# A change to a kernel

A Trainium2 kernel in Tile for eight cores. Each change is traced through the code before it is run; then its result is given, and at the end why.

## The inputs

From the reference program:

~~~python
kernel_name = 'mk_vit_tower_d1_tok_img4096_r4_6351e1'
~~~

The reference program's inputs, by name, type and shape, before any split over the cores:

~~~text
x: bfloat16 [32, 128, 64, 2]
L0_tok_log_dt: bfloat16 [128]
L0_tok_B: bfloat16 [128, 64, 2]
L0_tok_inv_A_real: bfloat16 [128, 64]
L0_tok_A_imag: bfloat16 [128, 64]
L0_attn_weight: bfloat16 [1024, 1024]
L0_attn_bias: bfloat16 [1024]
L0_ffn_W: bfloat16 [1024, 1024]
L0_ffn_b: bfloat16 [1024]
L0_ffn_A: bfloat16 [4, 8, 1024]
L0_ffn_Bm: bfloat16 [4, 1024, 8]
L0_ffn_Wr: bfloat16 [4, 1024]
~~~

## The kernel

This version passes the check below.

~~~python
import math
import numpy as np
from concourse import bass, mybir
from concourse.kernels.custom_comms.operand import get_peer_info
from concourse.libnrt import PhysicalAddress, logical_to_physical_core_id
F32 = mybir.dt.float32
BF = mybir.dt.bfloat16
ACT = mybir.ActivationFunctionType
ALU = mybir.AluOpType
MAGIC = 12582912.0
TWO_PI = 2.0 * math.pi * (1.0 - 5e-7)
EPS = 1e-5
PIECES = (((0, 4), (4, 8)),) * 2 + (((0, 2), (2, 4), (4, 6), (6, 8)),) * 2
STORES = (((0, 8),), ((0, 4), (4, 8)), ((0, 4), (4, 6), (6, 8)), ((0, 2), (2, 4), (4, 6), (6, 8)))
NT = 4
def input_shard_spec():
    c = ("core_a", "core_b", "hbm")
    return {
        "x": (None, c, None, None),
        "L0_tok_log_dt": (c,),
        "L0_tok_B": (c, None, None),
        "L0_tok_inv_A_real": (c, None),
        "L0_tok_A_imag": (c, None),
        "L0_attn_weight": (c, None),
        "L0_ffn_W": (c, None),
        "L0_ffn_b": (c,),
        "L0_ffn_Bm": (None, c, None),
    }
NA, NB = 16, 24
NL = NA + NB
GROUPS = ((0, 4), (4, 4), (8, 8))
def _constants():
    import ml_dtypes
    sgn = np.zeros((128, 5), np.float32)
    sgn[:, 0] = np.where(np.arange(128) % 2 == 0, 1.0, -1.0)
    sgn[:, 1:5] = [-2.0, 2.0, 2.0, -2.0]
    b = np.zeros((128, 256), np.float32)
    b[:, 0:128] = np.eye(128)
    for m in range(64):
        b[2 * m + 1, 128 + 2 * m] = 1.0
        b[2 * m, 128 + 2 * m + 1] = -1.0
    return sgn, b.astype(ml_dtypes.bfloat16)
def kernel(tc, ins, outs):
    nc = tc.nc
    out = outs[0]
    ks_, kb_ = _constants()
    table_s = nc.inline_tensor(ks_, name="s4d_signs")
    table_b = nc.inline_tensor(kb_, name="s4d_consts_bf16")
    from contextlib import ExitStack
    ENG = mybir.EngineType
    X = mybir.AxisListType.X
    with ExitStack() as es:
        pool = es.enter_context(tc.sbuf_pool(name="sb", bufs=1))
        work = es.enter_context(tc.sbuf_pool(name="work", bufs=2))
        ps_mm = es.enter_context(tc.psum_pool(name="ps_mm", bufs=3))
        ps_tr = es.enter_context(tc.psum_pool(name="ps_tr", bufs=2))
        ps_st = es.enter_context(tc.psum_pool(name="ps_st", bufs=2))
        ps_mi = es.enter_context(tc.psum_pool(name="ps_mi", bufs=1))
        es.enter_context(tc.manual_schedule(engines={ENG.PE, ENG.Activation, ENG.DVE, ENG.Pool, ENG.SP}))
        w1n = pool.tile([128, 1024], BF, name="w1n")
        w2n = pool.tile([128, 1024], BF, name="w2n")
        w1t = pool.tile([128, 4, 256], BF, name="w1t")
        w2t = [pool.tile([128, 512], BF, name="w2t0"), pool.tile([128, 640], BF, name="w2t1")]
        W1 = [pool.tile([128, 8, 256], BF, name=f"W1_{i}") for i in range(4)]
        W2 = [pool.tile([128, 8, 512], BF, name="W2_0"), pool.tile([128, 8, 640], BF, name="W2_1")]
        gat = [pool.tile([128, 8, 1024], BF, name=f"gat{t}") for t in range(NT)]
        kon = pool.tile([128, 16, NL], F32, name="kon")
        id16 = pool.tile([16, 16], F32, name="id16")
        sgn = pool.tile([128, 5], F32, name="sgn")
        nat0 = pool.tile([128, 128], F32, name="nat0")
        lags = pool.tile([128, NA + NB], F32, name="lags")
        kob = pool.tile([128, 256], BF, name="kob")
        ldt = pool.tile([16, 1], BF, name="ldt")
        iar = pool.tile([16, 64], BF, name="iar")
        aim = pool.tile([16, 64], BF, name="aim")
        bin_ = pool.tile([16, 128], BF, name="bin_")
        xin = pool.tile([32, 16, 128], BF, name="xin")
        acat = pool.tile([36, 1024], BF, name="acat")
        bmn = pool.tile([128, 33], BF, name="bmn")
        b1 = pool.tile([128, 1024], BF, name="b1")
        nc.sync.dma_start(out=ldt[:], in_=ins["L0_tok_log_dt"][:].unsqueeze(1))
        nc.sync.dma_start(out=iar[:], in_=ins["L0_tok_inv_A_real"][:, :])
        nc.sync.dma_start(out=aim[:], in_=ins["L0_tok_A_imag"][:, :])
        nc.sync.dma_start(out=w1n[:], in_=ins["L0_attn_weight"][:, :])
        nc.sync.dma_start(out=bin_[:], in_=ins["L0_tok_B"][:, :, :].rearrange("h n i -> h (n i)"))
        nc.sync.dma_start(out=kob[:], in_=table_b[:, :])
        nc.sync.dma_start(out=xin[:], in_=ins["x"][:, :, :, :].rearrange("c h n i -> c h (n i)"))
        nc.sync.dma_start(out=sgn[:], in_=table_s[:, :])
        nc.sync.dma_start(out=w2n[:], in_=ins["L0_ffn_W"][:, :])
        nc.sync.dma_start(out=b1[:], in_=ins["L0_attn_bias"][:].partition_broadcast(128))
        nc.sync.dma_start(out=acat[0:32, :], in_=ins["L0_ffn_A"][:, :, :].rearrange("e r i -> (e r) i"))
        nc.sync.dma_start(out=acat[32:36, :], in_=ins["L0_ffn_Wr"][:, :])
        nc.sync.dma_start(out=bmn[:, 0:32].rearrange("p (e r) -> p e r", e=4), in_=ins["L0_ffn_Bm"][:, :, :].rearrange("e o r -> o e r"))
        ones = pool.tile([128, 128], BF, name="ones")
        nc.vector.memset(ones[:], 1.0)
        nc.vector.memset(id16[:], 1.0)
        nc.vector.memset(nat0[:], 0.0)
        nc.vector.memset(nat0[32:33, :].rearrange("p (n i) -> p n i", i=2)[:, :, 1], -0.25)
        nc.vector.memset(kon[:], 0.0)
        nc.vector.memset(kon[32:33, :, NA:NA + 16], 1.0)
        nc.vector.memset(w2t[1][:, 512:640], 0.0)
        nc.sync.dma_start(out=w2t[1][33:34, 512:640], in_=ins["L0_ffn_b"][:].unsqueeze(0))
        nc.gpsimd.affine_select(out=id16[:], in_=id16[:], pattern=[[-1, 16]], base=0, channel_multiplier=1, compare_op=ALU.is_equal, fill=0.0)
        ok = dict(base=0, channel_multiplier=0, allow_small_or_imprecise_dtypes=True)
        nc.gpsimd.iota(lags[:, 0:8], pattern=[[128, 8]], **ok)
        nc.gpsimd.iota(lags[:, 8:16], pattern=[[128, 8]], **{**ok, "base": 1})
        nc.gpsimd.iota(lags[:, 16:32], pattern=[[1, 16]], **ok)
        nc.gpsimd.iota(lags[:, 32:40], pattern=[[16, 8]], **ok)
        nc.gpsimd.affine_select(out=kon[0:16], in_=lags[0:16].unsqueeze(1).to_broadcast([16, 16, NL]), pattern=[[-1, 16], [0, NL]], base=0,
                                channel_multiplier=1, compare_op=ALU.is_equal, fill=0.0)
        idb = kob[:, 0:128]
        swp = kob[:, 128:256]
        NP = sum(len(p) for p in PIECES)
        cc = es.enter_context(
            tc.collective(
                replica_groups=[list(range(8))],
                shared_outs=[w[:] for w in W1 + W2 + gat],
                sems=6 + NP,
            )
        )
        def transposes(c):
            p = ps_tr.tile([128, 1024], BF, name="p_tr", tag="tr")
            for ib in range(8):
                nc.tensor.transpose(p[:, 128 * ib:128 * ib + 128], c[:, 128 * ib:128 * ib + 128], idb)
            return p
        def share(all_, mine, sem):
            inc = cc.remote_dma_broadcast_einops(all_[:], mine, remote_sem=sem, repeat="R p f -> S p R f")
            cc.wait_inc(sem, inc, acquire=[all_[:]])
        p_d = ps_tr.tile([128, 512], F32, name="p_d", tag="tr")
        def warm(n, cols=512, p_d=p_d):
            for i in range(n):
                nc.tensor.matmul(p_d[:, 0:cols].rearrange("p (a b) -> p a b", b=128), lhsT=ones[:], rhs=ones[:].unsqueeze(1).to_broadcast([128, cols // 128, 128]), start=True, stop=True)
        dt = pool.tile([16, 1], F32, name="dt")
        sq = pool.tile([16, 2, 64], F32, name="sq")
        nat1 = pool.tile([16, 128], F32, name="nat1")
        half_pi = pool.tile([128, 1], F32, name="half_pi")
        epst = pool.tile([128, 1], F32, name="epst")
        zs = [pool.tile([128, 128], BF, name=f"z{i}") for i in range(2)]
        for z_ in zs:
            nc.vector.memset(z_[:], 0.0)
        nc.vector.memset(half_pi[:], math.pi / 2)
        nc.vector.memset(epst[:], EPS)
        def dup(ap):
            return ap.unsqueeze(2).to_broadcast([16, 64, 2])
        def prs(ap):
            return ap.rearrange("h (n i) -> h n i", i=2)
        natd = pool.tile([16, 128], F32, name="natd")
        ldtf = pool.tile([16, 1], F32, name="ldtf")
        nc.scalar.activation(dt[:], ldt[:], ACT.Exp)
        nc.vector.tensor_copy(ldtf[:], ldt[:])
        nc.scalar.activation(prs(natd[:]), dup(iar[:]), ACT.Exp, bias=ldtf[:, 0:1])
        nc.scalar.activation(prs(nat1[:]), dup(iar[:]), ACT.Exp)
        nc.vector.tensor_scalar(out=prs(nat0[0:16]), in0=dup(aim[:]), scalar1=dt[:, 0:1], scalar2=1.0 / (2.0 * math.pi), op0=ALU.mult, op1=ALU.mult)
        nc.scalar.activation(sq[:, 0], aim[:], ACT.Square)
        nc.scalar.activation(sq[:, 1], prs(nat1[:])[:, :, 0], ACT.Square)
        p_ar = ps_mi.tile([128, 4, 16], F32, name="p_ar", tag="mi")
        el = [pool.tile([128, n, NL], F32, name=f"el{g}") for g, (_, n) in enumerate(GROUPS)]
        cs = [pool.tile([128, 2, n, NL], F32, name=f"cs{g}") for g, (_, n) in enumerate(GROUPS)]
        ff_ = [pool.tile([128, 2, n * NL], F32, name=f"fr{g}") for g, (_, n) in enumerate(GROUPS)]
        fk = [pool.tile([128, n * NL], F32, name=f"fk{g}") for g, (_, n) in enumerate(GROUPS)]
        p_ang = {}
        def angles(g):
            lo, n = GROUPS[g]
            p_ang[g] = ps_mm.tile([128, n * NL], F32, name=f"p_t{g}", tag="mm")
            nc.tensor.matmul(p_ang[g][:], lhsT=nat0[:], rhs=kon[:, lo:lo + n].rearrange("p h l -> p (h l)"), start=True, stop=True)
        def decay_exponent(g):
            lo, n = GROUPS[g]
            nc.vector.tensor_tensor(out=el[g][:], in0=lags[:].unsqueeze(1).to_broadcast([128, n, NL]),
                                    in1=p_ar[:, 3, lo:lo + n].unsqueeze(2).to_broadcast([128, n, NL]), op=ALU.mult)
        def decay(g):
            nc.scalar.activation(el[g][:], el[g][:], ACT.Exp, scale=-1.0)
        def fraction(g, step=None):
            if step != 1:
                nc.vector.tensor_scalar(out=fk[g][:], in0=p_ang[g][:], scalar1=MAGIC, scalar2=None, op0=ALU.add)
            if step != 0:
                nc.vector.scalar_tensor_tensor(out=ff_[g][:, 1], in0=fk[g][:], scalar=MAGIC, in1=p_ang[g][:], op0=ALU.subtract, op1=ALU.subtract)
        def sin_cos(g):
            f = [ff_[g][:, q].rearrange("p (h l) -> p h l", l=NL) for q in (0, 1)]
            nc.scalar.activation(cs[g][:, 1], f[1], ACT.Sin, scale=-TWO_PI)
            nc.scalar.activation(cs[g][:, 0], f[0], ACT.Sin, scale=-TWO_PI, bias=half_pi[:, 0:1])
        nc.tensor.transpose(p_ar[:, 3], natd[:], id16[:])
        angles(0)
        angles(1)
        decay_exponent(0)
        decay_exponent(1)
        decay(0)
        decay(1)
        p1 = pool.tile([16, 128], F32, name="p1")
        p2 = pool.tile([16, 128], F32, name="p2")
        ff = pool.tile([16, 2, 128], F32, name="ff")
        m2 = pool.tile([16, 128], F32, name="m2")
        nc.gpsimd.tensor_tensor(out=prs(m2[:]), in0=dup(sq[:, 0]), in1=dup(sq[:, 1]), op=ALU.add)
        nc.gpsimd.tensor_tensor(out=p1[:], in0=bin_[:], in1=nat1[:], op=ALU.mult)
        nc.gpsimd.tensor_tensor(out=p2[:], in0=bin_[:], in1=dup(aim[:]), op=ALU.mult)
        nc.gpsimd.tensor_tensor(out=prs(ff[:, 0]), in0=dup(prs(p2[:])[:, :, 1]), in1=dup(prs(p1[:])[:, :, 0]), op=ALU.subtract)
        nc.gpsimd.tensor_tensor(out=prs(ff[:, 1]), in0=dup(prs(p1[:])[:, :, 1]), in1=dup(prs(p2[:])[:, :, 0]), op=ALU.add)
        nc.tensor.transpose(p_ar[:, 2], m2[:], id16[:])
        c1 = pool.tile([128, 1024], BF, name="w1_c")
        nsum = pool.tile([128, 1], F32, name="w1_nsum")
        junk = pool.tile([128, 512], BF, name="junk")
        rm = pool.tile([128, 16], F32, name="rm")
        rm4 = pool.tile([128, 4, 16], F32, name="rm4")
        f4 = pool.tile([128, 4, 16], F32, name="f4")
        nc.vector.tensor_tensor_reduce(out=junk[:], in0=w1n[:, 0:512], in1=w1n[:, 512:1024], scale=-1.0, scalar=0.0, op0=ALU.add, op1=ALU.add, accum_out=nsum[:])
        fraction(0)
        nc.vector.tensor_scalar(out=c1[:, 0:512], in0=w1n[:, 0:512], scalar1=1024.0, scalar2=nsum[:, 0:1], op0=ALU.mult, op1=ALU.add)
        nc.vector.scalar_tensor_tensor(out=ff_[0][:, 0], in0=ff_[0][:, 1], scalar=-1.0, in1=ff_[0][:, 1], op0=ALU.mult, op1=ALU.max)
        nc.vector.reciprocal(rm[:], p_ar[:, 2])
        nc.vector.tensor_scalar(out=c1[:, 512:1024], in0=w1n[:, 512:1024], scalar1=1024.0, scalar2=nsum[:, 0:1], op0=ALU.mult, op1=ALU.add)
        nc.vector.tensor_tensor(out=rm4[:], in0=rm[:].unsqueeze(1).to_broadcast([128, 4, 16]), in1=sgn[:, 1:5].unsqueeze(2).to_broadcast([128, 4, 16]), op=ALU.mult)
        sin_cos(0)
        p_x = ps_tr.tile([128, 512], BF, name="p_x", tag="tr")
        for h in range(16):
            nc.tensor.transpose(p_x[:, 32 * h:32 * h + 32], xin[:, h, :], kob[0:32, 0:32])
        warm(1)
        x1 = pool.tile([128, 512], BF, name="x1")
        nc.scalar.activation(x1[:], p_x[:], ACT.Copy, scale=sgn[:, 0:1])
        p_q = ps_mm.tile([128, 2, 16], F32, name="p_q", tag="mm")
        for q in range(2):
            nc.tensor.transpose(p_q[:, q], ff[:, q], id16[:])
        rib = [pool.tile([128, 2, n, NB], F32, name=f"rib{g}") for g, (_, n) in enumerate(GROUPS)]
        uu = [pool.tile([128, 2, n, 8], F32, name=f"uu{g}") for g, (_, n) in enumerate(GROUPS)]
        ras = {}
        def make_ra(g, eng=nc.vector):
            n = GROUPS[g][1]
            ras[g] = pool.tile([128, 2, n, NA], F32, name=f"ra{g}")
            eng.tensor_tensor(out=ras[g][:], in0=cs[g][:, :, :, 0:NA], in1=el[g][:, :, 0:NA].unsqueeze(1).to_broadcast([128, 2, n, NA]), op=ALU.mult)
        make_ra(0)
        nc.vector.tensor_tensor(out=f4[:].rearrange("p (a b) h -> p a b h", a=2), in0=p_q[:].unsqueeze(1).to_broadcast([128, 2, 2, 16]),
                                in1=rm4[:].rearrange("p (a b) h -> p a b h", a=2), op=ALU.mult)
        p_w = [ps_st.tile([128, 512], BF, name="p_w", tag="st") for _ in range(2)]
        for i in range(2):
            for ib in range(4):
                nc.tensor.transpose(p_w[i][:, 128 * ib:128 * ib + 128], c1[:, 512 * i + 128 * ib:512 * i + 128 * ib + 128], idb)
        warm(1, 256)
        p_x2 = ps_mm.tile([128, 512], F32, name="p_x2", tag="mm")
        x2 = pool.tile([128, 512], BF, name="x2")
        nc.tensor.matmul(p_x2[:], lhsT=swp, rhs=x1[:], start=True, stop=True)
        for i in range(2):
            nc.scalar.mul(w1t[:, 2 * i:2 * i + 2].rearrange("p a b -> p (a b)"), p_w[i][:], 1.0 / 1024.0)
            if i == 0:
                nc.scalar.copy(x2[:], p_x2[:])
        def make_u(g, between=(lambda: None,) * 3, eng=nc.vector):
            lo, n = GROUPS[g]
            sh = [128, 2, n, 8]
            ra = ras[g]
            dr = pool.tile(sh, F32, name=f"dr_{g}")
            u1 = pool.tile(sh, F32, name=f"u1_{g}")
            u2 = pool.tile(sh, F32, name=f"u2_{g}")
            fs = f4[:, :, lo:lo + n]
            eng.tensor_tensor(out=dr[:], in0=ra[:, :, :, 8:16], in1=ra[:, :, :, 0:8], op=ALU.subtract)
            between[0]()
            eng.tensor_tensor(out=u1[:], in0=dr[:, 0].unsqueeze(1).to_broadcast(sh), in1=fs[:, 2:4].unsqueeze(3).to_broadcast(sh), op=ALU.mult)
            eng.tensor_tensor(out=u2[:], in0=dr[:, 1].unsqueeze(1).to_broadcast(sh), in1=fs[:, 1:3].unsqueeze(3).to_broadcast(sh), op=ALU.mult)
            between[1]()
            eng.tensor_tensor(out=uu[g][:], in0=u1[:], in1=u2[:], op=ALU.add)
            between[2]()
        def make_rib(g):
            for q in (1, 0):
                nc.gpsimd.tensor_tensor(out=rib[g][:, q], in0=cs[g][:, q, :, NA:], in1=el[g][:, :, NA:], op=ALU.mult)
        V0, G1, G2 = {}, {}, {}
        def gen(t, engs, step=4, defer=False, between=(), first=None, last=None, gfirst=False):
            i, lo = ((0, 0), (1, 0), (2, 0), (2, 4))[t]
            v0 = work.tile([128, 4, 128], BF, name="v0")
            g1 = work.tile([128, 4, 8, 32], BF, name="g1")
            g2 = work.tile([128, 4, 8, 32], BF, name="g2")
            va = work.tile([128, 4, 8, 16], BF, name="va")
            vb = work.tile([128, 4, 8, 16], BF, name="vb")
            V0[t], G1[t], G2[t] = v0, g1, g2
            ev = {"v": nc.vector, "p": nc.gpsimd}
            vsh = [128, step, 8, 16]
            def v_(eng, v, q, k):
                hs = slice(lo + k, lo + k + step)
                eng.tensor_tensor(out=v[:, k:k + step], in0=rib[i][:, q, hs, 16:24].unsqueeze(3).to_broadcast(vsh),
                                  in1=rib[i][:, q, hs, 0:16].unsqueeze(2).to_broadcast(vsh), op=ALU.mult)
            def g_(eng, g, xx, q, k, n=step):
                gsh = [128, n, 8, 32]
                xv = xx[:, 128 * t + 32 * k:128 * t + 32 * (k + n)].rearrange("p (h c) -> p h c", h=n)
                eng.tensor_tensor(out=g[:, k:k + n], in0=xv.unsqueeze(2).to_broadcast(gsh),
                                  in1=uu[i][:, q, lo + k:lo + k + n, :].unsqueeze(3).to_broadcast(gsh), op=ALU.mult)
            for k in range(0, 4, step):
                w = engs[k // step]
                if not defer or gfirst:
                    g_(ev[w[0]], g1, x1, 0, k)
                    if first and k == 0:
                        first()
                    if gfirst:
                        g_(ev[w[3]], g2, x2, 1, k)
                v_(ev[w[1]], vb, 1, k)
                if last and k + step == 4:
                    last()
                v_(ev[w[2]], va, 0, k)
                if defer and not gfirst:
                    g_(ev[w[0]], g1, x1, 0, k)
                for i_ in between[k // step:k // step + 1]:
                    i_()
                if not gfirst:
                    for kk in range(k, k + step, 2):
                        g_(ev[w[3]], g2, x2, 1, kk, 2)
                def sub(k=k, w=w):
                    ev[w[4]].tensor_tensor(out=v0[:, k:k + step].rearrange("p h l -> p (h l)"), in0=va[:, k:k + step].rearrange("p h a b -> p (h a b)"),
                                           in1=vb[:, k:k + step].rearrange("p h a b -> p (h a b)"), op=ALU.subtract)
                if not defer:
                    sub()
            def finish(step, hs=slice(0, 4)):
                if step == 0:
                    sub()
                    return
                a, b = (g[:, hs].rearrange("p h a b -> p (h a b)") for g in (g1, g2))
                nc.vector.tensor_tensor(out=a, in0=a, in1=b, op=ALU.add)
                G2[t] = None
            return finish
        def share_w1(lo):
            for i in (lo, lo + 1):
                share(W1[i], w1t[:, i], cc.sems[i])
        make_rib(0)
        make_u(0, (lambda: None, lambda: fraction(1, 0), lambda: fraction(1, 1)))
        p_w2 = transposes(w2n)
        p_e = ps_st.tile([128, 512], F32, name="p_e", tag="st")
        warm(1, p_d=p_e)
        angles(2)
        p_a = ps_tr.tile([128, 8, 36], BF, name="p_a", tag="tr")
        at0 = pool.tile([128, 8, 36], BF, name="at0")
        at = pool.tile([128, 8, 36], BF, name="at")
        asum = pool.tile([128, 36], F32, name="asum")
        for ib in range(8):
            nc.tensor.transpose(p_a[:, ib, :], acat[:, 128 * ib:128 * ib + 128], kob[0:36, 0:36])
        gen(0, ("vppvv", "vpppv"), 2, between=(lambda: share_w1(0),))
        share_w1(2)
        def share_w2(i):
            share(W2[i], w2t[i][:], cc.sems[4 + i])
        S = [dict() for _ in range(NT)]
        def rstd_of(stats, name, want_std=None, want_mean=None):
            mv = work.tile([128, 2], F32, name=name + "mv")
            nc.vector.bn_aggr(mv[:], stats[:])
            lv = work.tile([128, 1], F32, name=name + "lv")
            nc.scalar.activation(lv[:], mv[:, 1:2], ACT.Ln, bias=epst[:, 0:1])
            r = work.tile([128, 1], F32, name=name + "r")
            nc.scalar.activation(r[:], lv[:], ACT.Exp, scale=-0.5)
            if want_std is not None:
                nc.scalar.activation(want_std, lv[:], ACT.Exp, scale=0.5)
                nc.scalar.copy(want_mean, mv[:, 0:1])
            return r
        def st(t, fill=None, split=False):
            ht = work.tile([128, 8, 128], BF, name="ht")
            for pr in range(2):
                p_k = ps_st.tile([128, 2, 8, 32], F32, name="p_k", tag="st")
                for j in range(2):
                    hh = 2 * pr + j
                    nc.tensor.matmul(p_k[:, j], lhsT=V0[t][:, hh, :], rhs=G1[t][:, hh], start=True, stop=G2[t] is None)
                    if G2[t] is not None:
                        nc.tensor.matmul(p_k[:, j], lhsT=V0[t][:, hh, :], rhs=G2[t][:, hh], start=False, stop=True)
                hv = ht[:, :, 64 * pr:64 * pr + 64].rearrange("p l (h c) -> p h l c", h=2)
                if split and pr == 1:
                    for l in (slice(0, 2), slice(2, 8)):
                        nc.scalar.copy(hv[:, :, l], p_k[:, :, l])
                else:
                    nc.scalar.copy(hv, p_k[:])
                if fill and pr == 0:
                    fill()
            S[t]["ht"] = ht
        def tr_pe(t):
            ht = S[t]["ht"]
            p_h = ps_tr.tile([128, 1024], BF, name="p_h", tag="tr")
            for ib in range(8):
                nc.tensor.transpose(p_h[:, 128 * ib:128 * ib + 128], ht[:, ib, :], idb)
            S[t]["ph"] = p_h
            S[t]["st1"] = work.tile([128, 2, 6], F32, name="st1")
        def tr_stats(t, i, rstd=True):
            if i < 2:
                nc.vector.bn_stats(S[t]["st1"][:, i, :], S[t]["ph"][:, 512 * i:512 * i + 512])
            if i > 0 and rstd:
                S[t]["r1"] = rstd_of(S[t]["st1"], "a")
        def tr_hb(t, hf):
            if hf == 0:
                S[t]["hb"] = work.tile([128, 1024], F32, name="hb")
            o = slice(512 * hf, 512 * hf + 512)
            nc.vector.tensor_tensor(out=S[t]["hb"][:, o], in0=S[t]["ph"][:, o], in1=b1[:, o], op=ALU.add)
        def attn(t, hf, ibs=range(8)):
            s = S[t]
            if ibs[0] == 0:
                if hf == 0:
                    s["h2"] = work.tile([128, 1024], BF, name="h2")
                s["pm", hf] = ps_mm.tile([128, 512], F32, name="p_m", tag="mm")
            p_m = s["pm", hf]
            for ib in ibs:
                nc.tensor.matmul(
                    p_m[:].rearrange("p (r o) -> p r o", r=4), lhsT=s["ht"][:, ib, :],
                    rhs=W1[ib // 2][:, 4 * hf:4 * hf + 4, 128 * (ib % 2):128 * (ib % 2) + 128],
                    start=(ib == 0), stop=(ib == 7))
        def attn_out(t, hf):
            s = S[t]
            o = slice(512 * hf, 512 * hf + 512)
            nc.vector.scalar_tensor_tensor(out=s["h2"][:, o], in0=s["pm", hf][:], scalar=s["r1"][:, 0:1], in1=s["hb"][:, o], op0=ALU.mult, op1=ALU.add)
        def attn_stats(t, hf, fill=None):
            s = S[t]
            if hf == 0:
                s["st2"] = work.tile([128, 2, 6], F32, name="st2")
            nc.vector.bn_stats(s["st2"][:, hf, :], s["h2"][:, 512 * hf:512 * hf + 512])
            if fill:
                fill()
            if hf == 1:
                s["z"] = zs[t % 2]
                s["r2"] = rstd_of(s["st2"], "b", want_std=s["z"][:, 33:34], want_mean=s["z"][:, 32:33])
        def h2_t(t, copy=nc.vector.tensor_copy, parts=((0, 1),)):
            s = S[t]
            if "h2t" not in s:
                s["h2t"] = work.tile([128, 8, 128], BF, name="h2t")
            for part in parts:
                part = (part,) if isinstance(part, int) else part
                if copy is None:
                    for k, (pool_, tag, c) in enumerate(((ps_tr, "tr", nc.scalar.copy), (ps_st, "st", nc.vector.tensor_copy))):
                        p_t = pool_.tile([128, 256], BF, name="p_t", tag=tag)
                        for ib in (4 * part[0] + 2 * k, 4 * part[0] + 2 * k + 1):
                            nc.tensor.transpose(p_t[:, 128 * (ib % 2):128 * (ib % 2) + 128], s["h2"][:, 128 * ib:128 * ib + 128], idb)
                        c(s["h2t"][:, ib - 1:ib + 1].rearrange("p i t -> p (i t)"), p_t[:])
                    continue
                p_t = ps_tr.tile([128, 512 * len(part)], BF, name="p_t", tag="tr")
                for k, i in enumerate(part):
                    for ib in range(4):
                        o = 512 * k + 128 * ib
                        nc.tensor.transpose(p_t[:, o:o + 128], s["h2"][:, 512 * i + 128 * ib:512 * i + 128 * ib + 128], idb)
                for k, i in enumerate(part):
                    copy(s["h2t"][:, 4 * i:4 * i + 4].rearrange("p i t -> p (i t)"), p_t[:, 512 * k:512 * k + 512])
        def route(t):
            s = S[t]
            p_g = ps_mi.tile([128, 36], F32, name="p_g", tag="mi")
            for ib in range(8):
                nc.tensor.matmul(p_g[:], lhsT=s["h2t"][:, ib, :], rhs=at[:, ib, :], start=(ib == 0), stop=(ib == 7))
            mx = work.tile([128, 1], F32, name="mx")
            nc.vector.reduce_max(mx[:], p_g[:, 32:36], axis=X)
            nm = work.tile([128, 1], F32, name="nm")
            nc.vector.tensor_scalar(out=nm[:], in0=mx[:], scalar1=s["r2"][:, 0:1], scalar2=-1.0, op0=ALU.mult, op1=ALU.mult)
            e = work.tile([128, 4], F32, name="e")
            se = work.tile([128, 1], F32, name="se")
            nc.scalar.activation(e[:], p_g[:, 32:36], ACT.Exp, scale=s["r2"][:, 0:1], bias=nm[:, 0:1], accum_out=se[:])
            s["g"] = (p_g, e, se)
        def gates(t):
            s = S[t]
            p_g, e, se = s["g"]
            rs = work.tile([128, 1], F32, name="rs")
            nc.vector.reciprocal(rs[:], se[:])
            nc.vector.scalar_tensor_tensor(
                out=s["z"][:, 0:32].rearrange("p (e r) -> p e r", e=4), in0=p_g[:, 0:32].rearrange("p (e r) -> p e r", e=4), scalar=rs[:, 0:1],
                in1=e[:].unsqueeze(2).to_broadcast([128, 4, 8]), op0=ALU.mult, op1=ALU.mult)
        def z_t(t):
            s = S[t]
            p_z = ps_mi.tile([128, 128], BF, name="p_z", tag="mi")
            nc.tensor.transpose(p_z[:], s["z"][:], idb)
            s["zt"] = work.tile([128, 128], BF, name="zt")
            nc.scalar.copy(s["zt"][:], p_z[:])
        def ffn(t, c0, c1_, ibs=range(8)):
            s = S[t]
            if ibs[0] == 0:
                s["po", c0] = ps_mm.tile([128, 128 * (c1_ - c0)], F32, name="p_o", tag="mm")
            for ib in ibs:
                nc.tensor.matmul(
                    s["po", c0][:].rearrange("p (r o) -> p r o", r=c1_ - c0), lhsT=s["h2t"][:, ib, :],
                    rhs=W2[ib // 4][:, c0:c1_, 128 * (ib % 4):128 * (ib % 4) + 128],
                    start=(ib == 0), stop=False)
        def ffn_low(t, c0, c1_):
            s = S[t]
            nc.tensor.matmul(s["po", c0][:].rearrange("p (r o) -> p r o", r=c1_ - c0), lhsT=s["zt"][:], rhs=W2[1][:, c0:c1_, 512:640], start=False, stop=True)
        def ffn_out(t, c0, c1_):
            s = S[t]
            for a, b in PIECES[t]:
                if c0 <= a and b <= c1_:
                    nc.vector.scalar_tensor_tensor(out=gat[t][:, 0, 128 * a:128 * b], in0=s["po", c0][:, 128 * (a - c0):128 * (b - c0)], scalar=s["r2"][:, 0:1],
                                                   in1=s["h2"][:, 128 * a:128 * b], op0=ALU.mult, op1=ALU.add)
        def w2_copy(i):
            nc.scalar.copy(w2t[i][:, 0:512], p_w2[:, 512 * i:512 * i + 512])
        def w2_sums():
            p_r = ps_mm.tile([128, 1], F32, name="p_r", tag="mm")
            for ib in range(8):
                nc.tensor.matmul(p_r[:], lhsT=w2t[ib // 4][:, 128 * (ib % 4):128 * (ib % 4) + 128], rhs=ones[:, 0:1], start=(ib == 0), stop=(ib == 7))
            nc.scalar.mul(bmn[:, 32:33], p_r[:], -0.5)
        nc.scalar.activation(ff_[1][:, 0], ff_[1][:, 1], ACT.Abs)
        sin_cos(1)
        w2_copy(0)
        make_rib(1)
        make_ra(1)
        fraction(2, 0)
        def state_0():
            st(0, split=True)
            w2_copy(1)
            fraction(2, 1)
        make_u(1, (state_0, lambda: decay_exponent(2), lambda: None))
        nc.scalar.activation(ff_[2][:, 0], ff_[2][:, 1], ACT.Abs)
        sin_cos(2)
        fin1 = gen(1, ("vpppv",), between=(lambda: share_w2(0),), defer=True)
        fin1(0)
        for hf in range(2):
            attn(0, hf, range(0, 2))
        tr_pe(0)
        w2_sums()
        attn(0, 0, range(2, 4))
        p_b = ps_mi.tile([33, 128], BF, name="p_b", tag="mi")
        nc.tensor.transpose(p_b[:], bmn[:], idb)
        nc.scalar.copy(at0[:], p_a[:])
        nc.scalar.mul(w2t[1][0:33, 512:640], p_b[:], 2.0)
        attn(0, 1, range(2, 4))
        p_s = ps_st.tile([128, 36], F32, name="p_s", tag="st")
        for ib in range(8):
            nc.tensor.matmul(p_s[:], lhsT=ones[:], rhs=at0[:, ib, :], start=(ib == 0), stop=(ib == 7))
        nc.scalar.preload_act_table_set("natural_log_exp_and_others")
        nc.scalar.mul(asum[:], p_s[:], -1.0 / 1024.0)
        decay(2)
        share_w2(1)
        tr_stats(0, 0)
        fin1(1, slice(0, 2))
        fin1(1, slice(2, 4))
        make_rib(2)
        make_ra(2, nc.gpsimd)
        make_u(2, eng=nc.gpsimd)
        nc.gpsimd.tensor_tensor(out=at[:], in0=at0[:], in1=asum[:].unsqueeze(1).to_broadcast([128, 8, 36]), op=ALU.add)
        attn(0, 0, range(4, 8))
        st(1)
        tr_stats(0, 1)
        attn(0, 1, range(4, 8))
        for hf in range(2):
            tr_hb(0, hf)
        for hf in range(2):
            attn_out(0, hf)
        attn(1, 0, range(5))
        h2_t(0, nc.scalar.copy, (0,))
        attn(1, 0, range(5, 7))
        h2_t(0, nc.scalar.copy, (1,))
        attn(1, 0, range(7, 8))
        for hf in range(2):
            attn_stats(0, hf)
        tr_pe(1)
        fin = [None] * NT
        for t in (2, 3):
            fin[t] = gen(t, ("ppppv",), defer=True, gfirst=(t == 2))
        for t in range(NT - 1):
            if t == 0:
                tr_stats(1, 0)
                route(0)
                tr_stats(1, 1, False)
                gates(0)
                ffn(0, 0, 4, range(8))
                z_t(0)
                tr_stats(1, 2)
                attn(1, 1, range(2))
            else:
                attn(t + 1, 0, range(4))
                tr_stats(t + 1, 0)
                route(t)
                tr_stats(t + 1, 1)
                gates(t)
                attn(t + 1, 0, range(4, 8))
            tr_hb(t + 1, 0)
            attn_out(t + 1, 0)
            if t + 2 < NT:
                tr_hb(t + 1, 1)
                attn_stats(t + 1, 0)
                for i in ((0, 1) if t else (1, 0)):
                    fin[t + 2](i)
                if t > 0:
                    ffn(t, 0, 4, range(6))
                    z_t(t)
                    ffn(t, 0, 4, range(6, 8))
                    attn(t + 1, 1, range(1))
                ffn_low(t, 0, 4)
                ffn_out(t, 0, 4)
                attn(t + 1, 1, range(1 if t else 2, 8))
                k = 4 if t else 6
                ffn(t, 4, 8, range(k))
                st(t + 2)
                attn_out(t + 1, 1)
                attn_stats(t + 1, 1)
                ffn(t, 4, 8, range(k, 8))
                ffn_low(t, 4, 8)
                ffn_out(t, 4, 8)
                h2_t(t + 1)
                tr_pe(t + 2)
            else:
                ffn(t, 0, 2)
                z_t(t)
                ffn(t, 2, 4, range(3))
                ffn_low(t, 0, 2)
                ffn_out(t, 0, 2)
                tr_hb(t + 1, 1)
                ffn(t, 2, 4, range(3, 8))
                ffn_low(t, 2, 4)
                ffn_out(t, 2, 4)
                attn_stats(t + 1, 0)
                attn(t + 1, 1)
                h2_t(t + 1, nc.scalar.copy, (0,))
                ffn(t, 4, 6, range(6))
                attn_out(t + 1, 1)
                attn_stats(t + 1, 1, fill=lambda: h2_t(t + 1, None, (1,)))
                ffn(t, 4, 6, range(6, 8))
                ffn_low(t, 4, 6)
                ffn_out(t, 4, 6)
                ffn(t, 6, 8, range(1))
                route(t + 1)
                ffn(t, 6, 8, range(1, 8))
                ffn_low(t, 6, 8)
                gates(t + 1)
                ffn_out(t, 6, 8)
        t = NT - 1
        ffn(t, 0, 2, range(5))
        z_t(t)
        ffn(t, 0, 2, range(5, 8))
        ffn(t, 2, 4, range(1))
        ffn_low(t, 0, 2)
        ffn_out(t, 0, 2)
        ffn(t, 2, 4, range(1, 8))
        ffn_low(t, 2, 4)
        ffn_out(t, 2, 4)
        for c, d in ((4, 6), (6, 8)):
            ffn(t, c, d)
            ffn_low(t, c, d)
            ffn_out(t, c, d)
        pieces = [(t, slice(128 * a, 128 * b)) for t in range(NT) for a, b in PIECES[t]]
        for arm in tc.SwitchCoreId([ENG.Pool], n=128):
            r = arm.logical % 8
            base = arm.logical - r
            pa0 = PhysicalAddress.from_phys(logical_to_physical_core_id(base))
            if r != 0:
                peer = get_peer_info(arm.pa, pa0)
                for i, (t, o) in enumerate(pieces):
                    cc.remote_dma(gat[t][:, r, o], gat[t][:, 0, o], remote_sem=cc.sems[6 + i], pid=peer.peer_pid,
                                  routing_id=peer.peer_routing_id, dma_engine_mask=peer.peer_dma_mask)
            else:
                tot = 0
                for q in range(1, 8):
                    paq = PhysicalAddress.from_phys(logical_to_physical_core_id(base + q))
                    tot += bin(get_peer_info(paq, pa0).peer_dma_mask).count("1")
                for i, (t, o) in enumerate(pieces):
                    cc.wait_inc(cc.sems[6 + i], tot, acquire=[gat[t][:, :, o]])
        ov = out.rearrange("c (r t h) l -> t h c r l", r=8, t=NT)
        pid = nc.sync.partition_id()
        with tc.If(pid == 0):
            for t in range(NT):
                for a, b in STORES[t]:
                    o = slice(128 * a, 128 * b)
                    nc.sync.dma_start(out=ov[t, :, :, :, o], in_=gat[t][:, :, o])
~~~

## The check

Each version is built for the chip and then run in the instruction-level simulator with its race detector on. The run must end, and the outputs must be finite and agree with the reference within bounds. A version can fail by a data race, a semaphore race, a deadlock, NaN or inf, wrong values, a read of memory that it has not written, or a refusal by the build. The simulator fills memory that was never written with NaN and refuses most reads of bytes that still belong to an earlier tile. Tile gives a tile its slot at its first write; tiles of one tag take their slots in the order in which the code first writes them, while other ready work may be reordered; a deadlock over slots is found when the kernel is built.

## Change 1, to the kernel above

~~~diff
--- before.py
+++ after.py
@@ -476,13 +476,18 @@
             nc.scalar.mul(bmn[:, 32:33], p_r[:], -0.5)
         nc.scalar.activation(ff_[1][:, 0], ff_[1][:, 1], ACT.Abs)
         sin_cos(1)
-        w2_copy(0)
+        nc.scalar.copy(at0[:], p_a[:])
         make_rib(1)
         make_ra(1)
         fraction(2, 0)
+        p_s = ps_mi.tile([128, 36], F32, name="p_s", tag="mi")
         def state_0():
             st(0, split=True)
-            w2_copy(1)
+            for i in range(2):
+                w2_copy(i)
+            for ib in range(8):
+                nc.tensor.matmul(p_s[:], lhsT=ones[:], rhs=at0[:, ib, :], start=(ib == 0), stop=(ib == 7))
+            nc.scalar.mul(asum[:], p_s[:], -1.0 / 1024.0)
             fraction(2, 1)
         make_u(1, (state_0, lambda: decay_exponent(2), lambda: None))
         nc.scalar.activation(ff_[2][:, 0], ff_[2][:, 1], ACT.Abs)
@@ -494,16 +499,11 @@
         tr_pe(0)
         w2_sums()
         attn(0, 0, range(2, 4))
+        attn(0, 1, range(2, 4))
         p_b = ps_mi.tile([33, 128], BF, name="p_b", tag="mi")
         nc.tensor.transpose(p_b[:], bmn[:], idb)
-        nc.scalar.copy(at0[:], p_a[:])
         nc.scalar.mul(w2t[1][0:33, 512:640], p_b[:], 2.0)
-        attn(0, 1, range(2, 4))
-        p_s = ps_st.tile([128, 36], F32, name="p_s", tag="st")
-        for ib in range(8):
-            nc.tensor.matmul(p_s[:], lhsT=ones[:], rhs=at0[:, ib, :], start=(ib == 0), stop=(ib == 7))
         nc.scalar.preload_act_table_set("natural_log_exp_and_others")
-        nc.scalar.mul(asum[:], p_s[:], -1.0 / 1024.0)
         decay(2)
         share_w2(1)
         tr_stats(0, 0)
~~~

### Trace

1. The diff, hunk by hunk.
 - Hunk 1a: `w2_copy(0)` after `sin_cos(1)` gives way to `nc.scalar.copy(at0[:], p_a[:])` (ScalarE, tag `tr` to SBUF).
 - Hunk 1b: `p_s` is declared in `ps_mi` tag `mi` (bufs=1), no longer `ps_st` tag `st` (bufs=2).
 - Hunk 1c: `state_0` now runs both `w2_copy`s, the eight `p_s` matmuls and the `asum` multiply before `fraction(2, 1)`.
 - Hunk 2: `attn(0, 1, range(2, 4))` moves ahead of `p_b`; the old at0 copy, `p_s` block and `asum` multiply leave.

2. at0. `p_a` is filled by eight transposes after `angles(2)`, so slices [:, 0..7, :] of 36 columns are written before `at0[:], p_a[:]` reads them. Their input `acat` has rows 0–31 and 32–35 loaded. The readers of `at0` are the `p_s` matmuls in `state_0` and the Pool `at` add, both later. Operands are PSUM into ScalarE and SBUF bf16 into TensorE, both legal. Every byte has its writer.

3. The `w2_copy(0)` delay. Who reads `w2t[0][:, 0:512]` before `state_0`? `share_w2(0)` sits in `gen(1, ...)` after `make_u(1, ...)`, and `w2_sums()` is later still. `state_0` is `between[0]` of that `make_u`, so i=0 and i=1 both come first. `p_w2` keeps its `tr` slot longer, but the next `tr` tile is `p_h` in `tr_pe(0)`, after `state_0`. This closes.

4. Tag `mi`, one slot. First writes are now `p_ar`, `p_s`, `p_b`, `p_g`. Suspicion: `p_ar` is still live when `p_s` is written. `decay_exponent(2)` reads `p_ar[:, 3, lo:lo + n]`, and it is `between[1]`, after `state_0` in the code. So the first `p_s` matmul must wait for that VectorE read. Is there a cycle?
 - VectorE's work up to that read is `make_ra(1)`, `fraction(2, 0)`, `dr`, `fraction(2, 1)`, `u1`, `u2`, then `decay_exponent(2)`.
 - `make_ra(1)` needs `cs[1]` (`sin_cos(1)`, earlier on ScalarE) and `el[1]` (decayed earlier).
 - `fraction(2, ·)` needs `p_ang[2]`, from `angles(2)`, earlier on TensorE than `p_s`.
 - `u1` and `u2` need `dr` and `f4`; `decay_exponent(2)` needs `lags` and writes a fresh `el[2]`.
 None reads `p_s`, `asum`, or anything TensorE issues after `p_s`.

5. The other engines in that wait. TensorE stalls at `p_s`, ib=0, with the `st(0)` matmuls already issued. ScalarE stalls at the `asum` multiply, having done `sin_cos(1)`, the at0 copy, the `st(0)` copies and both `w2_copy`s. Its next items, Abs on `ff_[2]` and `sin_cos(2)`, feed nothing before `decay_exponent(2)`. Pool's `make_rib(1)` needs only `cs[1]` and `el[1]`. The arrow runs VectorE to TensorE to ScalarE and does not return. The engines have separate instruction streams, as the Trainium skill's architecture page states, so VectorE can run past the stalled matmul. What remains is whether the builder, under `tc.manual_schedule`, lets VectorE's later read be placed while the earlier-written matmul waits. The stated slot rule orders first writes within a tag and leaves other ready work free; the internals of that call are not printed.

6. `p_s` contents. ib=0 has start=True, ib=1..6 add, ib=7 stops; 36 fp32 columns fit one bank. The Trainium skill's PSUM page says a first matmul clears the bits over its whole bank and quadrants. With the slot released from `p_ar` there is no other group in that bank. `p_b` next waits for the `asum` read, which is earlier on ScalarE than the multiply that reads `p_b`. No loop.

7. Tag `st`: `p_w`, `p_w`, `p_e`, two `p_k`, then `st(1)`'s `p_k`. One tile fewer only loosens it. Bank total stays 3+2+2+1 = 8.

8. `attn(0, 1, range(2, 4))` before `p_b`. It reads `W1[1]`, and `attn(0, 0, range(2, 4))` just before already waited for that tile. It adds to `s["pm", 1]`, opened by range(0, 2), in its own `mm` slot. Could `share_w2(1)` be held in a circle between cores? `W1[1]` comes from `share_w1(0)`, whose data is `w1t` and which stands ahead of `share_w2(1)` on Pool, so no.

9. Activation tables. Copy appears in every set by the Trainium skill's ScalarE page; the preload still precedes `decay(2)`. `asum` is written before the Pool `at` add reads it.

10. Weighing. No data loses its writer and no sum changes value. The riskiest access is the first `p_s` matmul into `p_ar`'s only slot; it closes on `decay_exponent(2)`, whose inputs all precede `p_s`. The remaining doubt is a build deadlock should order be stricter than per engine. The forecast is a pass, at the price of a short TensorE stall.

Verdict before the run: it passes the check (chance of passing: 73 in 100).

### Result

The version passed the check.

## Why change 1 passed

A near version deadlocked:

~~~text
concourse.bass_interp.DeadlockException: Deadlock detected!
Tile p_b_441 (needed by I-442, InstMatmult from kernel.py::503) is waiting for a slot of tag 'mi' of pool 'ps_mi' (bufs=1); all of that tag's slots are held by p_s_360.
If the tiles on a line above must be live at the same time, raise bufs= for their tag or give some of them another tag.
Core 0, ins I-443, InstActivation from kernel.py::504 deadlocked waiting for instruction I-442, InstMatmult from kernel.py::503 to complete in instruction I-443
Core 0, ins I-444, InstLoadActFuncSet from kernel.py::505 deadlocked waiting for instruction I-443, InstActivation from kernel.py::504 to start in instruction I-444
[cut]
~~~

From that version to this one:

~~~diff
--- before.py
+++ after.py
@@ -488,4 +488,5 @@
             for ib in range(8):
                 nc.tensor.matmul(p_s[:], lhsT=ones[:], rhs=at0[:, ib, :], start=(ib == 0), stop=(ib == 7))
+            nc.scalar.mul(asum[:], p_s[:], -1.0 / 1024.0)
             fraction(2, 1)
         make_u(1, (state_0, lambda: decay_exponent(2), lambda: None))
@@ -504,5 +505,4 @@
         nc.scalar.mul(w2t[1][0:33, 512:640], p_b[:], 2.0)
         nc.scalar.preload_act_table_set("natural_log_exp_and_others")
-        nc.scalar.mul(asum[:], p_s[:], -1.0 / 1024.0)
         decay(2)
         share_w2(1)
~~~

The change moves `p_s` into tag `mi` of `ps_mi`, which has `bufs=1`, between `p_ar` and `p_b`. Each tile must be finished with before the next can be first written. The likeliest break is the step from `p_s` to `p_b`.

The transpose into `p_b` needs the slot, and the last reader of `p_s` is `nc.scalar.mul(asum[:], p_s[:], -1.0 / 1024.0)`. Here it sits in `state_0`, ahead on ScalarE of `nc.scalar.mul(w2t[1][0:33, 512:640], p_b[:], 2.0)`. The slot is therefore freed without waiting for anything that reads `p_b`.

The near version wrote the `asum` line after that multiply and after the table preload. Its message says `p_b_441`, needed by I-442, waits for a slot held by `p_s_360`. I-443, at line 504, which the diff's second hunk shows to be the multiply reading `p_b`, waits for I-442, and I-444, the table load, waits for I-443. The `asum` read stood behind both, so ScalarE could not reach the line that frees the slot. The slot count comes from the code, the held slot from the message.

The earlier step also holds. The first `p_s` matmul waits for `decay_exponent(2)`, the last reader of `p_ar`, written after it. The VectorE work before that read needs nothing from `p_s` or `asum`.

The simulator pass settles nothing about the chip.

The trace in hindsight. The forecast was right. Step 6 decided it: `p_b` waits for the `asum` read, which is earlier on ScalarE than the multiply reading `p_b`. The near version's message shows that exactly this order matters. Step 5 left open whether the builder under `tc.manual_schedule` lets VectorE's later read of `p_ar` go ahead while the earlier-written matmul waits, and step 10 repeated it as a possible build deadlock. The pass settles that for this code. That builder behaviour is not printed. Step 10 named the `p_ar` wait as the riskiest access, while the near version broke at the `p_s` to `p_b` handover that step 6 had closed.

To carry over. Under `tc.manual_schedule`, when a tile moves into a pool tag with one slot, find its last reader and check that, on that reader's engine, it comes before any instruction that waits for the next tile of the tag; check the previous tile's late readers likewise.
